# A change to a kernel

A Trainium2 kernel in Tile for eight cores. Each change is traced through the code before it is run; then its result is given, and at the end why.

## The inputs

From the reference program:

~~~python
kernel_name = 'mk_seq_postln_d1_jaxref_r8_2afdf5'
~~~

The reference program's inputs, by name, type and shape, before any split over the cores:

~~~text
L0_attn_mu: bfloat16 [4, 1024, 128]
L0_attn_Wq: bfloat16 [128, 128]
L0_attn_bq: bfloat16 [128]
L0_attn_Wk: bfloat16 [128, 128]
L0_attn_bk: bfloat16 [128]
L0_attn_Wv: bfloat16 [128, 128]
L0_attn_bv: bfloat16 [128]
L0_attn_Wm1: bfloat16 [256, 128]
L0_attn_bm1: bfloat16 [128]
L0_attn_Wm2: bfloat16 [128, 128]
L0_attn_bm2: bfloat16 [128]
L0_attn_Wo: bfloat16 [256, 128]
L0_attn_bo: bfloat16 [128]
L0_ffn_norm_scale: bfloat16 [128]
L0_ffn_w_router: bfloat16 [8, 128]
L0_ffn_w_up: bfloat16 [8, 512, 128]
L0_ffn_w_down: bfloat16 [8, 128, 256]
~~~

## The kernel

This version passes the check below.

~~~python
import numpy as np
import concourse.bass as bass
import concourse.tile as tile
from concourse import mybir
F32 = mybir.dt.float32
BF = mybir.dt.bfloat16
ALU = mybir.AluOpType
AF = mybir.ActivationFunctionType
SCALE = 1.0 / float(np.sqrt(128.0))
NEG = -1.0e30
EIGHT = ("core_a", "core_b", "hbm")
GROUP = [list(range(8))]
def input_shard_spec():
    return {
        "L0_attn_mu": (("core_a", "core_b"), None, None),
        "L0_ffn_w_up": (EIGHT, None, None),
        "L0_ffn_w_down": (EIGHT, None, None),
    }
def kernel(tc, ins, outs):
    nc = tc.nc
    out = outs[0]
    pid = nc.tensor.partition_id()
    h = nc.tensor.snap(pid % 2)
    mu = ins["L0_attn_mu"]
    A = lambda n: ins["L0_attn_" + n]
    Fi = lambda n: ins["L0_ffn_" + n]
    with (
        tc.sbuf_pool(name="const", bufs=1) as cp,
        tc.sbuf_pool(name="work", bufs=2) as wp,
        tc.sbuf_pool(name="work4", bufs=4) as wp4,
        tc.psum_pool(name="ps2", bufs=1) as ps2,
        tc.psum_pool(name="ps1", bufs=1) as ps1,
        tc.manual_schedule(),
    ):
        sp, pe, act, dve, pool = nc.sync, nc.tensor, nc.scalar, nc.vector, nc.gpsimd
        ct = lambda name, shape, dt=BF: cp.tile(shape, dt, name=name)
        rot = [0, 1, 2, 3]
        def mm(name, shape, dt=F32, b=None):
            if b is None:
                b = rot.pop(0)
                rot.append(b)
            return ps1.tile(shape, dt, name=name, tag=f"b{b}")
        def off(w):
            a = {0: 2, 1: 515, 2: 1, 3: 514, 4: 0}[w]
            return a + h * 514 if w % 2 == 0 else a - h * 513
        offs = [pe.snap(off(w)) for w in range(5)]
        offs_hi = [pe.snap(off(w) + 256) for w in range(5)]
        off_hi = offs_hi[0]
        moff = pe.snap(1 - h)
        mu_sb = ct("mu_sb", [128, 4, 2, 128])
        wq, wk, wv, wm2 = (ct(n, [128, 128]) for n in ("wq", "wk", "wv", "wm2"))
        wm1, wo = ct("wm1", [128, 2, 128]), ct("wo", [128, 2, 128])
        wup, wdn = ct("wup", [128, 2, 2, 128]), ct("wdn", [128, 256])
        wr, bo_row = ct("wr", [8, 128]), ct("bo_row", [1, 128])
        col = {n: ct("col_" + n, [128, 1]) for n in ("bq", "bm1", "bm2", "bv", "ns")}
        as_col = lambda v: v[:].rearrange("(p o) -> p o", o=1)
        mu_v = mu[0].rearrange("(B p r) d -> p B r d", p=128, r=2)
        sp.dma_start(out=mu_sb[:, 2:4], in_=mu_v[:, 2:4])
        sp.dma_start(out=wq[:], in_=A("Wq")[:, :])
        sp.dma_start(out=wk[:], in_=A("Wk")[:, :])
        sp.dma_start(out=mu_sb[:, 0:2], in_=mu_v[:, 0:2])
        sp.dma_start(out=wv[:], in_=A("Wv")[:, :])
        sp.dma_start(out=wm2[:], in_=A("Wm2")[:, :])
        sp.dma_start(out=wo[:], in_=A("Wo").rearrange("(t p) d -> p t d", p=128))
        sp.dma_start(out=bo_row[:], in_=A("bo")[:].rearrange("(o d) -> o d", o=1))
        sp.dma_start(out=wup[:], in_=Fi("w_up")[0].rearrange("(g p c) d -> p g c d", g=2, c=2))
        sp.dma_start(out=wdn[:], in_=Fi("w_down")[0])
        sp.dma_start(out=wm1[:], in_=A("Wm1").rearrange("(t p) d -> p t d", p=128))
        sp.dma_start(out=wr[:], in_=Fi("w_router")[:, :])
        junk = ct("junk", [128, 640])
        dve.memset(junk[:], 0.0)
        act.preload_act_table_set("exp_and_others")
        ident = ct("ident", [128, 128])
        pool.memset(ident[:], 0.0)
        pool.affine_select(out=ident[:], in_=ident[:], compare_op=ALU.not_equal, fill=1.0,
                           base=0, pattern=[[-1, 128]], channel_multiplier=1)
        X = ct("X", [128, 2 * 514])
        Xv = X[:].rearrange("d (r c) -> d r c", r=2)
        pool.memset(Xv[:, :, 0:2], 0.0)
        pool.dma_start(out=col["bq"][:], in_=as_col(A("bq")))
        pool.dma_start(out=col["bm2"][:], in_=as_col(A("bm2")))
        pool.dma_start(out=col["bv"][:], in_=as_col(A("bv")))
        f_ns = ct("f_ns", [128, 1], F32)
        mask = ct("mask", [128, 129])
        pool.memset(mask[:], 0.0)
        pool.affine_select(out=mask[:], in_=mask[:], compare_op=ALU.is_ge, fill=NEG,
                           base=0, pattern=[[-1, 129]], channel_multiplier=1)
        pool.dma_start(out=col["ns"][:], in_=as_col(Fi("norm_scale")))
        pool.dma_start(out=col["bm1"][:], in_=as_col(A("bm1")))
        mh = ct("mh", [128, 2, 1], F32)
        pool.memset(mh[:], -0.5)
        vp = ct("vp", [128, 2, 4, 129])
        pool.memset(vp[:, :, :, 128:129], 1.0)
        ones = ct("ones", [1, 128])
        pool.memset(ones[:], 1.0)
        pool.tensor_copy(f_ns[:], col["ns"][:])
        def warm(n, ap, first=0, cols=512):
            for _ in range(n):
                pe.matmul(ap[:, 0:cols], junk[:, bass.ds(first, 128)], junk[:, 0:cols], start=True, stop=True, skip_group_check=True)
        jt = mm("junkp", [128, 512])
        warm(1, jt[:], h)
        warm(1, jt[:])
        def mu_T(half):
            t = mm("tp", [128, 2, 256], BF)
            for r in range(2):
                for B in range(2):
                    pe.transpose(t[:, r, 128 * B : 128 * B + 128], mu_sb[:, 2 * half + B, r], ident[:])
            dve.tensor_copy(Xv[:, :, 2 + 256 * half : 258 + 256 * half], t[:])
        mu_T(1)
        wqkT, M, bqk, q2 = ct("wqkT", [128, 2, 128]), ct("M", [128, 128]), ct("bqk", [128, 1], F32), ct("q2", [128, 512])
        tk = mm("tp", [128, 2, 128], BF)
        pe.transpose(tk[:, 0], wq[:], ident[:])
        pe.transpose(tk[:, 1], wk[:], ident[:])
        act.copy(wqkT[:], tk[:])
        Mp = mm("Mp", [128, 512])
        warm(1, Mp[:], cols=256)
        mu_T(0)
        pe.matmul(Mp[:, 0:128], wqkT[:, 0], wqkT[:, 1], start=True, stop=True)
        pe.matmul(Mp[:, 128:129], wqkT[:, 1], col["bq"][:], start=True, stop=True)
        act.copy(M[:], Mp[:, 0:128])
        dve.tensor_copy(bqk[:], Mp[:, 128:129])
        def qmm(half):
            cs = slice(256 * half, 256 * half + 256)
            qp = mm("qp", [128, 256])
            warm(half, qp[:], cols=256)
            pe.matmul(qp[:], M[:], X[:, bass.ds(off_hi if half else offs[0], 256)], start=True, stop=True)
            if not half:
                act.activation(q2[:, cs], qp[:], AF.Identity, bias=bqk[:])
            else:
                dve.tensor_scalar(q2[:, cs], qp[:], bqk[:], None, ALU.add)
        z, st, mv = ct("z", [128, 4, 128], F32), ct("st", [128, 4, 6], F32), ct("mv", [128, 4, 2], F32)
        L = ct("L", [128, 4, 128], F32)
        R1, R2 = ct("r1", [128, 4, 1], F32), ct("r2", [128, 4, 1], F32)
        xn, xT, wgt = ct("xn", [128, 4, 128]), ct("xT", [128, 512]), ct("wgt", [128, 4, 8])
        eps_ln = ct("eps_ln", [128, 1], F32)
        pool.memset(eps_ln[:], 1e-5)
        wT = ct("wT", [128, 2, 128])
        tw = mm("tp", [128, 2, 128], BF)
        pe.transpose(tw[:, 0], wv[:], ident[:])
        pe.transpose(tw[:, 1], wm2[:], ident[:])
        act.copy(wT[:], tw[:])
        qmm(1)
        qmm(0)
        def bank(tag, name, shape, dt=F32):
            return (ps2 if tag[0] == "s" else ps1).tile(shape, dt, name=name, tag=tag)
        half = {"A": 2, "B": 0}
        F, G = "A", "B"
        f0, g0 = half[F], half[G]
        OPS, BANK, V = {}, {}, {}
        every = {j0: ct(f"every{j0}", [128, 2, 8, 128]) for j0 in (0, 2)}
        out_v = out.rearrange("b (B p r) d -> p B b (r d)", p=128, r=2)
        z2, st2, mv2, r3 = ct("z2", [128, 4, 128], F32), ct("st2", [128, 4, 6], F32), ct("mv2", [128, 4, 2], F32), ct("r3", [128, 4, 1], F32)
        o, nmr = ct("o", [128, 4, 128]), ct("nmr", [128, 2, 1], F32)
        T = {}
        def tile_of(n, shape, dt=F32):
            T[n] = bank(BANK[n], n[:2], shape, dt)
            return T[n]
        def op(name):
            def put(f):
                OPS[name] = f
                return f
            return put
        sil, brow, w2 = ct("sil", [128, 4, 512]), ct("brow", [128, 128]), ct("w2", [128, 2, 128])
        mine, W = ct("mine", [128, 6, 128]), ct("W", [128, 8, 6, 128])
        rz, m8, nm = ct("rz", [128, 4, 1], F32), ct("m8", [128, 4, 8], F32), ct("nm", [128, 4, 1], F32)
        wrT = ct("wrT", [128, 8])
        ex, P, PT = ([ct(f"{n}{j}", [128, 2, 128 * (j + 1)]) for j in range(4)] for n in ("ex", "p", "pT"))
        dv = wdn[:].rearrange("d (h c) -> d c h", c=2)
        @op("wfa")
        def _():
            pe.matmul(tile_of("wfa", [128, 128])[:], wT[:, 0], wo[:, 1], start=True, stop=True)
        @op("wfb")
        def _():
            pe.matmul(tile_of("wfb", [128, 128])[:], wT[:, 1], wo[:, 0], start=True, stop=True)
        @op("w2a")
        def _(eng):
            (dve.tensor_copy if eng == "DVE" else act.copy)(w2[:, 0], T["wfa"][:])
        @op("w2b")
        def _(eng):
            if eng == "DVE":
                dve.tensor_scalar(w2[:, 1], T["wfb"][:], 0.25, None, ALU.mult)
            else:
                act.mul(w2[:, 1], T["wfb"][:], 0.25)
        @op("bp")
        def _():
            t = tile_of("bp", [128, 128])
            pe.matmul(t[:], col["bm2"][:].to_broadcast([128, 128]), wo[:, 0], start=True, stop=False)
            pe.matmul(t[:], col["bv"][:].to_broadcast([128, 128]), wo[:, 1], start=False, stop=False)
            pe.matmul(t[:], ones[:], bo_row[:], start=False, stop=True)
        @op("brow")
        def _(eng):
            (dve.tensor_copy if eng == "DVE" else act.copy)(brow[:], T["bp"][:])
        @op("tu")
        def _():
            t = tile_of("tu", [128, 4, 128], BF)
            for i in range(4):
                pe.transpose(t[:, i], wup[:, i // 2, i % 2], ident[:])
        @op("mu")
        def _(eng):
            if eng == "DVE":
                dve.tensor_scalar(mine[:, 0:4], T["tu"][:], f_ns[:], None, ALU.mult)
            else:
                act.activation(mine[:, 0:4], T["tu"][:], AF.Copy, scale=f_ns[:])
        @op("td")
        def _():
            t = tile_of("td", [128, 2, 128], BF)
            for c in range(2):
                pe.transpose(t[:, c], dv[:, c], ident[:])
        @op("md")
        def _(eng):
            if eng == "DVE":
                dve.tensor_scalar(mine[:, 4:6], T["td"][:], 0.5, None, ALU.mult)
            else:
                act.mul(mine[:, 4:6], T["td"][:], 0.5)
        @op("sW")
        def _():
            with tc.collective(replica_groups=GROUP, shared_outs=[W[:]], sems=1) as cw:
                (recv,) = cw.sems
                inc = cw.remote_dma_broadcast_einops(W[:].rearrange("p e c d -> p e (c d)"), mine[:].rearrange("p c d -> p (c d)"),
                                                     remote_sem=recv, repeat="R p f -> S p R f")
                cw.wait_inc(recv, inc, acquire=[W[:]])
        for r in range(2):
            @op(f"vq{r}")
            def _(r=r):
                t = tile_of(f"vq{r}", [128, 4, 128])
                for B in range(4):
                    pe.matmul(t[:, B], Xv[:, r, 2 + 128 * B : 130 + 128 * B], w2[:, 0], start=True, stop=True)
            @op(f"vp{r}")
            def _(eng, r=r):
                (dve.tensor_copy if eng == "DVE" else act.copy)(vp[:, r, :, 0:128], T[f"vq{r}"][:])
        def define_slot(j):
            K = 128 * (j + 1)
            @op(f"S{j}")
            def _():
                t = tile_of(f"S{j}", [128, 2, 512] if j >= 2 else [128, 2, 256])
                V["S", j] = t[:, :, 0:K]
                for r in range(2):
                    pe.matmul(t[:, r, 0:K], q2[:, 128 * j : 128 * j + 128], Xv[:, r, 2 : 2 + K],
                              start=(j >= 2 or r == 0), stop=False, skip_group_check=True)
                    m_ap = mask[:, 0:128] if r == 0 else mask[:, bass.ds(moff, 128)]
                    pe.matmul(t[:, r, K - 128 : K], ident[:], m_ap, start=False, stop=True, skip_group_check=True)
            @op(f"mx{j}")
            def _():
                dve.max(m8[:, j], V["S", j])
            @op(f"nm{j}")
            def _():
                dve.tensor_scalar(nm[:, j], m8[:, j, 0:1], -SCALE, None, ALU.mult)
            @op(f"ex{j}")
            def _():
                act.activation(ex[j][:], V["S", j], AF.Exp, bias=nm[:, j], scale=SCALE)
            @op(f"sel{j}")
            def _():
                dve.scalar_tensor_tensor(P[j][:], V["S", j], m8[:, j, 7:8], ex[j][:], ALU.is_ge, ALU.mult)
            @op(f"pt{j}")
            def _():
                t = tile_of(f"pt{j}", [128, 2, K], BF)
                for r in range(2):
                    for B in range(j + 1):
                        pe.transpose(t[:, r, 128 * B : 128 * B + 128], P[j][:, r, 128 * B : 128 * B + 128], ident[:])
            @op(f"pe{j}")
            def _(eng):
                (dve.tensor_copy if eng == "DVE" else act.copy)(PT[j][:], T[f"pt{j}"][:])
            @op(f"G{j}")
            def _():
                BANK[f"G{j}"] = BANK[f"g{j}"]
                V["G", j] = g = tile_of(f"G{j}", [128, 129])[:]
                for n in range(2 * j + 2):
                    r, B = divmod(n, j + 1)
                    pe.matmul(g, PT[j][:, r, 128 * B : 128 * B + 128], vp[:, r, B], start=(n == 0), stop=(n == 2 * j + 1))
        for j in range(4):
            define_slot(j)
        @op("tabS")
        def _():
            act.preload_act_table_set("silu_and_others")
        def define_local(H, j0):
            js = slice(j0, j0 + 2)
            cs = slice(128 * j0, 128 * j0 + 256)
            def l_mm(ap, lhsT, rhs):
                if ("L", H) not in V:
                    BANK["L" + H] = BANK["L" + H]
                    V["L", H] = tile_of("L" + H, [128, 2, 128])
                n = V["Ln", H] = V.get(("Ln", H), 0) + 1
                t = V["L", H]
                pe.matmul(t[:] if ap is None else t[:, ap], lhsT, rhs, start=(n == 1), stop=(n == 10), skip_group_check=True)
            @op("Lb" + H)
            def _():
                l_mm(None, ident[:], mu_sb[:, js, bass.ds(h, 1), :])
                l_mm(None, ident[:], brow[:].unsqueeze(1).to_broadcast([128, 2, 128]))
            for i in range(2):
                @op(f"p{H}{i}")
                def _(i=i):
                    t = tile_of(f"p{H}{i}", [128, 2, 256])
                    for k in range(2):
                        w = 2 * i + k + 1
                        first = offs[0] if j0 == 0 else off_hi
                        pe.matmul(t[:, k], wm1[:, 0], X[:, bass.ds(first, 256)], start=True, stop=False, skip_group_check=True)
                        pe.matmul(t[:, k], wm1[:, 1], X[:, bass.ds(offs[w] if j0 == 0 else offs_hi[w], 256)], start=False, stop=True, skip_group_check=True)
                @op(f"s{H}{i}")
                def _(i=i):
                    act.activation(sil[:, 2 * i : 2 * i + 2, cs], T[f"p{H}{i}"][:], AF.Silu, bias=col["bm1"][:])
                @op(f"Lp{H}{i}")
                def _(i=i):
                    for w in (2 * i, 2 * i + 1):
                        for k in range(2):
                            l_mm(k, sil[:, w, 128 * (j0 + k) : 128 * (j0 + k) + 128], w2[:, 1])
            @op("Le" + H)
            def _(eng):
                (dve.tensor_copy if eng == "DVE" else act.copy)(L[:, js], V["L", H][:])
        for H, j0 in half.items():
            define_local(H, j0)
        @op("twr")
        def _():
            t = tile_of("twr", [128, 8], BF)
            pe.transpose(t[:], wr[:], ident[0:8, 0:8])
        @op("wrT")
        def _():
            act.activation(wrT[:], T["twr"][:], AF.Copy, scale=f_ns[:])
        def define_half(H):
            j0 = half[H]
            js = slice(j0, j0 + 2)
            xs = xT[:, 128 * j0 : 128 * j0 + 256]
            l8, ls, dl, mk, th = (ct(n + H, [128, 2, k], F32) for n, k in (("l8", 8), ("ls", 1), ("dl", 8), ("mk", 8), ("th", 8)))
            wf32 = ct("wf" + H, [128, 2, 8], F32)
            for t in range(2):
                @op(f"xn{H}{t}")
                def _(eng, j=j0 + t):
                    e = dve if eng == "DVE" else pool
                    e.tensor_scalar(xn[:, j], z[:, j], mv[:, j, 0:1], R2[:, j], ALU.subtract, ALU.mult)
            @op("tp" + H)
            def _():
                xt = tile_of("tp" + H, [128, 256], BF)
                for i in range(2):
                    pe.transpose(xt[:, 128 * i : 128 * i + 128], xn[:, j0 + i], ident[:])
            @op("xT" + H)
            def _(eng):
                (dve.tensor_copy if eng == "DVE" else act.copy)(xs, T["tp" + H][:])
            @op("lg" + H)
            def _():
                V["lg", H] = tile_of("lg" + H, [128, 512])[:, 0:16].rearrange("p (j e) -> p j e", j=2)
                for i in range(2):
                    j = j0 + i
                    pe.matmul(V["lg", H][:, i], xT[:, 128 * j : 128 * j + 128], wrT[:], start=True, stop=True)
            @op("max" + H)
            def _():
                for i in range(2):
                    dve.max(l8[:, i], V["lg", H][:, i])
            @op("ls" + H)
            def _():
                dve.tensor_tensor(ls[:], l8[:, :, 0:1], l8[:, :, 1:2], ALU.add)
            @op("dl" + H)
            def _():
                dve.scalar_tensor_tensor(dl[:], ls[:].to_broadcast([128, 2, 8]), -0.5, V["lg", H][:], ALU.mult, ALU.add)
            @op("mk" + H)
            def _():
                dve.tensor_tensor(mk[:], V["lg", H][:], l8[:, :, 1:2].to_broadcast([128, 2, 8]), ALU.is_ge)
            @op("th" + H)
            def _():
                act.activation(th[:], dl[:], AF.Tanh)
            @op("wgt" + H)
            def _():
                dve.scalar_tensor_tensor(wf32[:], th[:], 1.0, mk[:], ALU.add, ALU.mult)
                dve.scalar_tensor_tensor(wgt[:, js], th[:], 1.0, mk[:], ALU.add, ALU.mult)
            @op("r1a" + H)
            def _():
                pool.tensor_scalar(R1[:, js], mv[:, js, 1:2], 0.25, 2.5e-6, ALU.mult, ALU.add)
            @op("r1" + H)
            def _():
                pool.tensor_tensor(R1[:, js], R1[:, js], mh[:], ALU.pow)
            for q in range(4):
                define_pair(H, j0, q, xs, wf32)
        def define_pair(H, j0, q, xs, wf32):
            k = f"{H}{q}"
            sg = ct("sg" + k, [128, 2, 2, 256])
            dg = ct("dg" + k, [128, 2, 2, 128])
            xw = ct("xw" + k, [128, 2, 256])
            @op("g" + k)
            def _():
                gp = tile_of("g" + k, [128, 2, 2, 256])
                for i in range(2):
                    for c in range(2):
                        pe.matmul(gp[:, i, c], W[:, 2 * q + i, 2 + c], xs, start=True, stop=True)
            @op("si" + k)
            def _():
                act.activation(sg[:], T["g" + k][:], AF.Silu)
            for i in range(2):
                @op(f"dg{k}{i}")
                def _(eng, i=i):
                    e = 2 * q + i
                    if eng == "DVE":
                        for t in range(2):
                            dve.tensor_scalar(dg[:, i, t], ident[:], wf32[:, t, e : e + 1], None, ALU.mult)
                    else:
                        wv_ = wgt[:, j0 : j0 + 2, e : e + 1].to_broadcast([128, 2, 128])
                        pool.affine_select(out=dg[:, i], in_=wv_, compare_op=ALU.is_equal, fill=0.0,
                                           base=0, pattern=[[0, 2], [-1, 128]], channel_multiplier=1)
            @op("xp" + k)
            def _():
                xp = tile_of("xp" + k, [128, 2, 256])
                for i in range(2):
                    for t in range(2):
                        pe.matmul(xp[:, i, 128 * t : 128 * t + 128], xn[:, j0 + t], dg[:, i, t], start=True, stop=True)
            @op("xw" + k)
            def _(eng):
                (dve.tensor_copy if eng == "DVE" else act.copy)(xw[:], T["xp" + k][:])
            def down(i_hh, i, c, t, lo):
                key = ("y", j0, t if H == G else 0)
                n = V[key] = V.get(key, 0) + 1
                pe.matmul(V["yt", H][t], i_hh[:, c, lo : lo + 128], W[:, 2 * q + i, 4 + c],
                          start=(n == 1), stop=(n == (16 if H == G else 32)), skip_group_check=True)
            def y_tiles():
                if ("yt", H) not in V:
                    if H == F:
                        y = bank(BANK["y" + F], "yF", [128, 2, 128])
                        V["yt", H] = [y[:, 0], y[:, 1]]
                    else:
                        V["yt", H] = [bank(BANK[f"y{G}{t}"], "yG", [128, 128])[:] for t in range(2)]
            if k == LAST:
                for t in range(2):
                    hs = ct(f"hh{k}{t}", [128, 2, 2, 128])
                    @op(f"up{k}{t}")
                    def _(t=t):
                        up = tile_of(f"up{k}{t}", [128, 2, 2, 128])
                        for i in range(2):
                            for c in range(2):
                                pe.matmul(up[:, i, c], W[:, 2 * q + i, c], xw[:, i, 128 * t : 128 * t + 128], start=True, stop=True)
                    @op(f"hh{k}{t}")
                    def _(eng, t=t, hs=hs):
                        dve.tensor_tensor(hs[:], T[f"up{k}{t}"][:], sg[:, :, :, 128 * t : 128 * t + 128], ALU.mult)
                    @op(f"dn{k}{t}")
                    def _(t=t, hs=hs):
                        y_tiles()
                        for i in range(2):
                            for c in range(2):
                                down(hs[:, i], i, c, t, 0)
                return
            hh = [ct(f"hh{k}{i}", [128, 2, 256]) for i in range(2)]
            ub = ct("ub" + k, [128, 2, 2, 256])
            for i in range(2):
                @op(f"up{k}{i}")
                def _(i=i):
                    up = tile_of(f"up{k}{i}", [128, 2, 256])
                    for c in range(2):
                        pe.matmul(up[:, c], W[:, 2 * q + i, c], xw[:, i], start=True, stop=True)
                @op(f"ub{k}{i}")
                def _(i=i):
                    act.copy(ub[:, i], T[f"up{k}{i}"][:])
                @op(f"hh{k}{i}")
                def _(eng, i=i):
                    if eng == "POOL":
                        pool.tensor_tensor(hh[i][:], ub[:, i], sg[:, i], ALU.mult)
                    else:
                        dve.tensor_tensor(hh[i][:], T[f"up{k}{i}"][:], sg[:, i], ALU.mult)
            @op("dn" + k)
            def _():
                y_tiles()
                for t in range(2):
                    for i in range(2):
                        for c in range(2):
                            down(hh[i], i, c, t, 128 * t)
        LAST = G + "3"
        for H in "AB":
            define_half(H)
        for j in range(4):
            @op(f"rz{j}")
            def _(j=j):
                dve.reciprocal(rz[:, j], V["G", j][:, 128:129])
            @op(f"z{j}")
            def _(j=j):
                dve.scalar_tensor_tensor(z[:, j], V["G", j][:, 0:128], rz[:, j], L[:, j], ALU.mult, ALU.add)
            @op(f"bn{j}")
            def _(j=j):
                dve.bn_stats(st[:, j], z[:, j])
            @op(f"ag{j}")
            def _(j=j):
                dve.bn_aggr(mv[:, j], st[:, j])
        for H, j0 in half.items():
            @op("r2a" + H)
            def _(js=slice(j0, j0 + 2)):
                pool.tensor_scalar(R2[:, js], mv[:, js, 1:2], 1.0 + 1e-6, 1e-11, ALU.mult, ALU.add)
            @op("r2" + H)
            def _(js=slice(j0, j0 + 2)):
                pool.tensor_tensor(R2[:, js], R2[:, js], mh[:], ALU.pow)
        def norm2_z(j):
            H = "A" if j >= 2 else "B"
            dve.scalar_tensor_tensor(z2[:, j], z[:, j], R1[:, j], V["yt", H][j % 2], ALU.mult, ALU.add)
        def norm2_s(j):
            dve.bn_stats(st2[:, j], z2[:, j])
        def norm2_a(j):
            dve.bn_aggr(mv2[:, j], st2[:, j])
        def norm2_o(j):
            dve.tensor_scalar(o[:, j], z2[:, j], mv2[:, j, 0:1], r3[:, j], ALU.subtract, ALU.mult)
        for n, f in (("z2", norm2_z), ("st", norm2_s), ("agg", norm2_a)):
            @op(n + F)
            def _(f=f):
                f(f0)
                f(f0 + 1)
            for t in (0, 1):
                @op(f"{n}{G}{t}")
                def _(f=f, j=g0 + t):
                    f(j)
        fs = slice(f0, f0 + 2)
        @op("r3a")
        def _():
            pool.tensor_scalar(r3[:, fs], mv2[:, fs, 1:2], 1e-5, None, ALU.add)
        @op("r3")
        def _():
            pool.tensor_tensor(r3[:, fs], r3[:, fs], mh[:], ALU.pow)
        @op("nmr")
        def _():
            pool.tensor_scalar(nmr[:], mv2[:, fs, 0:1], -1.0, None, ALU.mult)
            pool.tensor_tensor(nmr[:], nmr[:], r3[:, fs], ALU.mult)
        @op("o" + F)
        def _(eng):
            for j in (f0, f0 + 1):
                if eng == "ACT":
                    act.activation(o[:, j], z2[:, j], AF.Identity, bias=nmr[:, j - f0], scale=r3[:, j])
                else:
                    norm2_o(j)
        @op("tab")
        def _():
            act.preload_act_table_set("natural_log_exp_and_others")
        for t in (0, 1):
            @op(f"ln{G}{t}")
            def _(j=g0 + t):
                act.activation(r3[:, j], mv2[:, j, 1:2], AF.Ln, bias=eps_ln[:])
            @op(f"exp{G}{t}")
            def _(j=g0 + t):
                act.activation(r3[:, j], r3[:, j], AF.Exp, scale=-0.5)
        for i in range(8):
            @op(f"J{i}")
            def _(i=i):
                t = tile_of(f"J{i}", [128, 512])
                warm(1, t[:])
        PROGRAM = (
            "tu wfa S0 mu:ACT w2a:DVE S1 mx0 vq1 mx1 S2 vp1:ACT td S3 nm0 mx2 md:ACT ex0 wfb bp sW w2b:ACT nm1 nm2 brow:ACT "
            "mx3 pB1 ex1 vq0 ex2 nm3 sel0 ex3 sel1 J0 sel2 tabS pt1 pB0 pe1:DVE pA0 vp0:DVE sB1 pt2 sel3 sB0 pt0 LpB1 LbB "
            "pe0:ACT LpB0 sA0 G0 G1 LeB:DVE pe2:ACT pA1 rz0 rz1 z0 LpA0 z1 sA1 twr pt3 bn0 bn1 ag0 ag1 wrT LbA pe3:DVE r2aB "
            "LpA1 r2B G2 LeA:DVE G3 xnB0:POOL xnB1:DVE rz2 r1aB z2 tpB r1B rz3 xTB:DVE z3 gB1 bn2 bn3 lgB gB0 ag3 ag2 siB1 "
            "maxB r2aA lsB r2A dlB mkB thB siB0 gB3 wgtB xnA0:POOL xnA1:DVE dgB30:DVE dgB21:POOL tpA siB3 dgB31:DVE "
            "dgB01:POOL gB2 xTA:DVE dgB00:POOL lgA dgB20:POOL xpB3 siB2 maxA xpB0 dgB11:POOL lsA xpB2 mkA dlA dgB10:POOL "
            "xwB0:DVE gA3 thA xwB3:ACT xpB1 wgtA xwB2:DVE upB00 siA3 dgA20:POOL upB31 dgA10:POOL hhB00:DVE gA2 dgA00:POOL "
            "xwB1:ACT upB21 hhB31:DVE dgA01:POOL upB30 siA2 dgA11:POOL upB20 hhB21:DVE gA1 dgA30:POOL dgA21:POOL ubB20 "
            "hhB30:DVE xpA0 upB11 siA1 gA0 xwA0:DVE hhB20:POOL upB01 hhB11:DVE siA0 upB10 xpA2 dgA31:POOL hhB01:DVE upA00 "
            "r1aA xpA1 xwA2:ACT hhA00:DVE upA01 xpA3 xwA1:ACT upA20 hhA01:DVE xwA3:ACT dnB30 dnB2 hhB10:DVE tab upA30 upA31 "
            "hhA30:DVE dnB1 ubA20 dnB0 hhA31:DVE upA21 hhA20:POOL z2B0 upA10 hhA21:DVE dnB31 ubA10 dnA3 z2B1 upA11 stB0 "
            "hhA10:POOL stB1 dnA2 aggB0 aggB1 hhA11:DVE lnB1 dnA0 expB1 lnB0 r1A expB0 oB1 dnA1 oB0 J7 z2A J5 stA aggA r3a "
            "r3 oA:DVE snA "
        )
        BANK.update(dict(zip(
            "wfa wfb bp tu td S3 S2 S1 S0 vq0 vq1 pA0 pA1 pB0 pB1 LA LB pt3 pt2 pt1 pt0 g3 g2 g1 g0 twr tpA tpB lgA lgB yA yB0 yB1 gA0 xpA0 upA00 upA01 gA1 xpA1 upA10 upA11 gA2 xpA2 upA20 upA21 gA3 xpA3 upA30 upA31 gB0 xpB0 upB00 upB01 gB1 xpB1 upB10 upB11 gB2 xpB2 upB20 upB21 gB3 xpB3 upB30 upB31 J0 J5 J7".split(),
            "b0 b0 b1 b1 b1 s1 s0 b3 b2 b1 b0 s0 s1 b2 b0 b0 b0 s0 b3 b3 b1 b2 b1 b2 b1 b1 b2 b0 b2 b2 b2 b2 b3 s1 b0 b2 s1 s0 b3 b0 b1 s1 s0 s0 b1 s0 b1 b1 s1 s1 b1 b1 b1 s0 b2 b0 b3 s1 b3 b2 b3 s0 b0 b1 b0 b2 b1 b0".split())))
        def run(items):
            for item in items:
                name, _, eng = item.partition(":")
                if eng:
                    OPS[name](eng)
                else:
                    OPS[name]()
        items = PROGRAM.split()
        n = items.index("sW") + 1
        run(items[:n])
        with tc.collective(replica_groups=GROUP, shared_outs=[every[f0][:], every[g0][:]], sems=4) as cc:
            incs = {}
            def send(j):
                incs[j] = cc.remote_dma_broadcast_einops(every[j // 2 * 2][:, j % 2], o[:, j], remote_sem=cc.sems[j], repeat="R p f -> S p R f")
            def take(j):
                e = every[j // 2 * 2][:, j % 2]
                cc.wait_inc(cc.sems[j], incs[j], acquire=[e])
                sp.dma_start(out=out_v[:, j], in_=e.rearrange("p (b r) d -> p b (r d)", r=2))
            @op("sn" + F)
            def _():
                send(f0)
                send(f0 + 1)
            for t in (0, 1):
                @op(f"o{G}{t}")
                def _(j=g0 + t):
                    norm2_o(j)
                    send(j)
            run(items[n:])
            take(f0)
            take(f0 + 1)
            for t in (1, 0):
                take(g0 + t)
~~~

## The check

Each version is built for the chip and then run in the instruction-level simulator with its race detector on. The run must end, and the outputs must be finite and agree with the reference within bounds. A version can fail by a data race, a semaphore race, a deadlock, NaN or inf, wrong values, a read of memory that it has not written, or a refusal by the build. The simulator fills memory that was never written with NaN and refuses most reads of bytes that still belong to an earlier tile. Tile gives a tile its slot at its first write; tiles of one tag take their slots in the order in which the code first writes them, while other ready work may be reordered; a deadlock over slots is found when the kernel is built.

## Change 1, to the kernel above

~~~diff
--- before.py
+++ after.py
@@ -504,7 +504,7 @@
             pool.tensor_scalar(r3[:, fs], mv2[:, fs, 1:2], 1e-5, None, ALU.add)
         @op("r3")
         def _():
-            pool.tensor_tensor(r3[:, fs], r3[:, fs], mh[:], ALU.pow)
+            pool.tensor_scalar(r3[:, fs], mv2[:, fs, 1:2], 1e-5, -0.5, ALU.add, ALU.pow)
         @op("nmr")
         def _():
             pool.tensor_scalar(nmr[:], mv2[:, fs, 0:1], -1.0, None, ALU.mult)
@@ -577,7 +577,5 @@
                     norm2_o(j)
                     send(j)
             run(items[n:])
-            take(f0)
-            take(f0 + 1)
-            for t in (1, 0):
-                take(g0 + t)
+            for j in (g0 + 1, g0, f0, f0 + 1):
+                take(j)
~~~

### Trace

1. The diff, hunk by hunk.
- Hunk 1, op `r3`: `pool.tensor_tensor(r3[:, fs], r3[:, fs], mh[:], ALU.pow)` becomes `pool.tensor_scalar(r3[:, fs], mv2[:, fs, 1:2], 1e-5, -0.5, ALU.add, ALU.pow)`. It touches SBUF `r3` and `mv2`, drops the read of `mh`, and stays on GpSimd. No PSUM bank and no pool tag is touched.
- Hunk 2, the tail: the four `take(j)` calls change order. This touches `cc.sems[0..3]`, `incs`, `every[0]`, `every[2]`, `out_v` and the SP queue.

2. Indices. `F = "A"`, so `f0 = 2` and `fs = slice(2, 4)`; `g0 = 0`. The output `r3[:, 2:4]` is [128, 2, 1] F32 and the input `mv2[:, 2:4, 1:2]` is [128, 2, 1] F32. The shapes agree. Both tiles come from `ct`, hence SBUF, which GpSimd can reach.

3. Are the new read bytes written? PROGRAM ends `z2A J5 stA aggA r3a r3 oA:DVE snA`. `aggA` runs `norm2_a(2)` and `norm2_a(3)`, that is `dve.bn_aggr(mv2[:, j], st2[:, j])`. Both columns of rows 2 and 3 of `mv2` are written before `r3` is traced. Tile draws the read-after-write edge from those two writes.

4. Neighbours on GpSimd. `r3a` still runs just before: `pool.tensor_scalar(r3[:, fs], mv2[:, fs, 1:2], 1e-5, None, ALU.add)`. Its result is now overwritten unread. Is this write-after-write a race? Both instructions are outside any critical section and name the same tile range, so Tile tracks the pair. Each Q7 core also serves the same 16 partitions in both. The next reader, `oA:DVE`, runs `norm2_o(2)` and `norm2_o(3)` with `r3[:, j]` as pointer scalar and depends on the last writer. `lnB*` and `expB*` write `r3[:, 0]` and `r3[:, 1]`, which are disjoint from rows 2 and 3.

5. Values. Old: (var + 1e-5) stored in F32, then raised to `mh = -0.5`. New: op0 adds 1e-5, op1 raises to -0.5. The formula is the same. The variance is non-negative, so the base is at least 1e-5 and the result is finite, at most about 316.

6. Is `ALU.pow` legal as op1 of a GpSimd `tensor_scalar`? Every `pow` in the passing version has one form: `pool.tensor_tensor(R1[:, js], R1[:, js], mh[:], ALU.pow)`, the same for `R2`, and the old `r3`. Each needs a preceding `tensor_scalar` and the constant tile `mh`, memset to -0.5 for this use only. The GpSimd `tensor_scalar` calls use only `mult`, `add` and `subtract`. On the latency-critical tail, `r3a` then `r3` cost two instructions where one fused one would do, and half B goes through `Ln` and `Exp` with a table load. The new line is therefore the first instruction of this opcode, engine and ALU operation. The Trainium skill does not say which ALU operations GpSimd accepts in `tensor_scalar`. Its page "GPSIMD Engine Reference" states that each opcode is dispatched to its own software kernel, so support for `pow` under `tensor_tensor` does not carry over to `tensor_scalar`. The builder's check is not printed. The question stays open, and the detour through `mh` at three places leans toward a restriction.

7. Hunk 2 by hand. The old order was 2, 3, 1, 0; the new order is 1, 0, 2, 3. Sends are traced as `oB1` (j=1), `oB0` (j=0), `snA` (j=2, then 3), all inside `run(items[n:])`, so `incs[j]` exists for every `take`.
- j=1: waits `cc.sems[1]`, acquires `every[0][:, 1]`, stores `out_v[:, 1]`.
- j=0: `cc.sems[0]`, `every[0][:, 0]`, `out_v[:, 0]`.
- j=2: `cc.sems[2]`, `every[2][:, 0]`, `out_v[:, 2]`.
- j=3: `cc.sems[3]`, `every[2][:, 1]`, `out_v[:, 3]`.

8. Semaphore race? Each j has its own semaphore, with one broadcast from each core and one `wait_inc` for `incs[j]`. No wait can be met by another slice's increments, and no wait was removed.

9. Deadlock? All four sends precede the first wait in trace order on every core, and no send depends on a `take`. The new order follows the order of the sends. The four stores name disjoint `B` slices of `out`, and each follows its own `acquire=[e]`, so their completion order is irrelevant.

10. Weighing. Hunk 2 closes on the per-slice semaphore and on `acquire=[e]`. Hunk 1 closes on data, ordering and arithmetic. What remains is step 6: `ALU.pow` in a GpSimd `tensor_scalar`, a form that the kernel avoids everywhere else. Such a fault would be met at build, on every schedule, before anything runs. If the form is accepted, nothing else found stops the run and the values agree. The printed lines support the refusal only indirectly; the forecast is that the build refuses the instruction, with a pass as the alternative.

Verdict before the run: the build refuses it (chance of passing: 40 in 100).

### Result

The version was refused by the build.

~~~text
AssertionError: tensor_scalar on nc.gpsimd: op0=add and op1=pow must each be one of bypass, add, subtract, mult, max, min, is_equal, is_gt, is_ge, is_le, is_lt, the Pool engine's TENSOR_SCALAR op set (neuron-cc: NCC_IXCG966 "Instruction engine check failed (Pool)"; a bit-vector op pair is a Vector-engine-only form there, NCC_IBIR766). not_equal and the bit-vector ops run on nc.vector.tensor_scalar; divide, pow, mod and abs_max on neither engine's tensor_scalar
~~~

## Trying a fix

Step 6 found this fault: it doubted `ALU.pow` as op1 of a GpSimd `tensor_scalar`. The message names exactly `op0=add and op1=pow` on `nc.gpsimd`, from the new line of op `r3`; its allowed list has `add` but no `pow`. The tensor form through `mh` is the accepted one.

~~~diff
--- before.py
+++ after.py
@@ -505,5 +505,5 @@
         @op("r3")
         def _():
-            pool.tensor_scalar(r3[:, fs], mv2[:, fs, 1:2], 1e-5, -0.5, ALU.add, ALU.pow)
+            pool.tensor_tensor(r3[:, fs], r3[:, fs], mh[:], ALU.pow)
         @op("nmr")
         def _():
~~~

The restored line is the passing version's own, reads what `r3a` wrote, and uses the same `pow` form as `R1` and `R2`, so the refusal goes. The reordered `take` calls stay. The risk left is there: all four sends precede them, each slice has its own semaphore and `acquire=[e]`, and the stores are disjoint. A second fault hidden by the build refusal is possible but unlikely. Chance of passing: 92 in 100.

The patched version passed the check.

The run confirms that the restored `r3` line builds and that the `take` order 1, 0, 2, 3 passes with it; the patched version was not run on a chip. The patch cures the fault by removing the refused operation and adds no order. It takes hunk 1 back whole, so op `r3` again reads `mh` and what `r3a` wrote, and it keeps the reordering of hunk 2. The code shows no other place to mend.

## Why change 1 failed

The case turns on a rule of the builder, taken from its message: on GpSimd, both ALU operations of a `tensor_scalar` must belong to that instruction's own set. VectorE's `tensor_scalar` would not take the fused form either. Before the change, each `pow` stood in a GpSimd `tensor_tensor` against `mh`, after a `tensor_scalar` whose operations were all in the set.

On a chip. The build refuses this version, so no program exists and nothing reaches a chip.

The trace in hindsight. Step 6 decided it, as an inference from the kernel's habit, since the builder's check was not printed. Its remark that one fused instruction would do in place of `r3a` and `r3` is false: the builder takes that `tensor_scalar` on neither engine. Step 7 reads `cc.wait_inc` as a wait in sequence; it only declares a count, and the store that reads the acquired slice waits for it. The patched version keeps the `take` order 1, 0, 2, 3 and passed, which agrees with steps 8 and 9. The values of the fused form in step 5 were never run.

To carry over. When an ALU operation moves to another instruction or engine, as when a `tensor_tensor` against a constant tile is folded into a `tensor_scalar` with an immediate, check each ALU operation against that instruction's set on that engine.
